# A change to a kernel

A Trainium2 kernel in raw Bass. Each change is traced through the code before it is run; then its result is given, and at the end why.

## The inputs

The reference program's inputs, by name, type and shape:

~~~text
x: float32 [2, 256, 128]
ctx_1024: float32 [2, 512, 128]
mask_BxSxS2_bk1: bool [2, 256, 512]
L0_attn_ln1_g: float32 [128]
L0_attn_ln1_b: float32 [128]
L0_attn_ln_g: float32 [128]
L0_attn_ln_b: float32 [128]
L0_attn_w1_w: float32 [128, 128]
L0_attn_w1_b: float32 [128]
L0_attn_v1_w: float32 [128, 128]
L0_attn_v1_b: float32 [128]
L0_attn_w2_w: float32 [128, 128]
L0_attn_w2_b: float32 [128]
L0_attn_conv_w: float32 [128, 1, 3]
L0_attn_dt_w: float32 [128, 128]
L0_attn_dt_b: float32 [128]
L0_attn_Bp_w: float32 [128, 16]
L0_attn_Bp_b: float32 [16]
L0_attn_Cp_w: float32 [128, 16]
L0_attn_Cp_b: float32 [16]
L0_attn_A_log: float32 [128, 16]
L0_attn_D_p: float32 [128]
L0_attn_ln2_g: float32 [128]
L0_attn_ln2_b: float32 [128]
L0_attn_ff1_w: float32 [128, 384]
L0_attn_ff1_b: float32 [384]
L0_attn_ff2_w: float32 [384, 128]
L0_attn_ff2_b: float32 [128]
L0_xattn_cos: float32 [512, 32]
L0_xattn_sin: float32 [512, 32]
L0_xattn_ln_lat_g: float32 [128]
L0_xattn_ln_lat_b: float32 [128]
L0_xattn_ln_ctx_g: float32 [128]
L0_xattn_ln_ctx_b: float32 [128]
L0_xattn_Wq: float32 [128, 1024]
L0_xattn_Wkv: float32 [128, 2048]
L0_xattn_Wo: float32 [1024, 128]
L0_xattn_bo: float32 [128]
L0_ffn_router_w: float32 [8, 128]
L0_ffn_expert_w1: float32 [8, 512, 128]
L0_ffn_expert_w2: float32 [8, 128, 512]
L1_attn_Wd_q_w: float32 [128, 64]
L1_attn_Wd_q_b: float32 [64]
L1_attn_Wu_q_w: float32 [64, 128]
L1_attn_Wu_q_b: float32 [128]
L1_attn_Wq_r_w: float32 [64, 128]
L1_attn_Wq_r_b: float32 [128]
L1_attn_Wk_r_w: float32 [128, 128]
L1_attn_Wk_r_b: float32 [128]
L1_attn_Wd_kv_w: float32 [128, 64]
L1_attn_Wd_kv_b: float32 [64]
L1_attn_Wu_k_w: float32 [64, 128]
L1_attn_Wu_k_b: float32 [128]
L1_attn_Wu_v_w: float32 [64, 128]
L1_attn_Wu_v_b: float32 [128]
L1_attn_Wo_w: float32 [128, 128]
L1_attn_Wo_b: float32 [128]
L1_xattn_Wq: float32 [128, 16, 8]
L1_xattn_bq: float32 [16, 8]
L1_xattn_Wk: float32 [128, 16, 8]
L1_xattn_bk: float32 [16, 8]
L1_xattn_Wv: float32 [128, 16, 8]
L1_xattn_bv: float32 [16, 8]
L1_xattn_Wo: float32 [16, 8, 128]
L1_xattn_bo: float32 [128]
L1_ffn_gate_w: float32 [32, 128]
L1_ffn_e_bias: float32 [32]
L1_ffn_up_w: float32 [32, 64, 128]
L1_ffn_down_w: float32 [32, 128, 64]
L1_ffn_shared_up_w: float32 [256, 128]
L1_ffn_shared_down_w: float32 [128, 256]
~~~

## The kernel

This version passes the check below. Parts that the changes do not touch are left out, as marked.

~~~python
from contextlib import ExitStack
import numpy as np
from concourse import mybir
P = 128
D = 128
B, T = 2, 256
N = B * T
NJ = N // P
CS = 512
NC_TILES = B * CS // P
STATE = 16
GD = P // STATE
NG = D // GD
H = 16
# ... lines 15 to 44 left out
def program(nc, a, out):
# ... lines 46 to 48 left out
    with ctx:
# ... lines 50 to 116 left out
        xT = sb("xT", [P, N])
# ... lines 118 to 215 left out
        S = {k: sem(k) for k in (
# ... lines 217 to 219 left out
            "spread_d", "spread_x", "dA_done", "dBx_done", "scan_done", "hC_done", "y_ps",
# ... lines 221 to 226 left out
            "cdown_ps", "cdown_done", "qk_ps", "qk_done", "va_ps", "va_done",
            "kx_ps", "kx_done", "vx_ps", "vx_done", "mask_done",
            "g1_ps", "g1_exp", "cmb_done", "cmbT_ps", "cms_done", "up1_ps", "relu_done", "cb_ps",
            "h1_done", "sq_done", "y1_ps", "ones",
            "scratch", "x_stack", "x_zero0", "x_zero1", "fours_pool", "fours_dve", "fours_act", "nm_ps", "ones_col", "sel_k", "a_k_parts",
            "x_k_parts")}
        for L in "ax":
            for k in ("q_parts", "spread_ps", "spread", "smax_ps",
                      "redmax", "mT_ps", "nm_done", "nm_stack0", "nm_stack1", "s_ps", "e_exp",
                      "e_used", "o_sb",
                      "oT_ps", "o_norm", "aT_ps", "aT_done", "y_ps"):
                S[f"{L}_{k}"] = sem(f"{L}_{k}")
        def tiles_of(name):
            return NC_TILES if name == "ctx" else NJ // B if name in HALVES else NJ
        def normed_tiles(name, j=None):
            tiles = [tiles_of(n) for n in NORMS[:NORMS.index(name) + 1]]
            return sum(tiles) if j is None else sum(tiles[:-1]) + j + 1
        def own(eng, chain):
            count = [0]
            def link(ins, beside=None):
                count[0] += 1
                at = count[0]
                ins.then_inc(chain, 1)
                if beside:
                    beside()
                eng.wait_ge(chain, at)
            return link
        ORDER = ([(0, 0), (0, 1), (1, 0), (1, 1), (2, 0), (3, 0), (2, 1), (3, 1)]
                 + [(q, i) for i in (2, 3) for q in range(4)])
        QUADS = ([(0, 0, 1), (0, 0, 2), (0, 1, 1), (0, 1, 2), (1, 0, 1), (0, 2, 1), (1, 1, 1), (1, 2, 1)]
                 + [(0, 2, 2)] + [(1, i, 2) for i in range(PARTS)]
                 + [(kind, i, q) for q in (3, 0) for kind in range(2) for i in range(PARTS)])
        QUAD_SEMS = {1: ("second_quads", 1), 2: ("late_quads", 1), 3: ("second_quads", 2), 0: ("late_quads", 2)}
# ... lines 260 to 266 stand in the diff
        def heads_of(L, k):
            b, i = divmod(k, H // GROUP[L])
            return b, GROUP[L] * i
        def row_steps(L):
            return 2 * GROUP[L] * KEYS[L] // 512
        def row_of(L, m):
            k, i = divmod(m, row_steps(L))
            b, h = heads_of(L, k)
            return b, i % 2, h + i // 2 * (512 // KEYS[L])
        def first_slots(L):
            slots = []
            for m in range(AHEAD[L]):
# ... lines 279 to 285 stand in the diff
            slots, m, last = [], AHEAD[L], groups(L)
            k = sum(kind == "max" for kind, _ in first_slots(L))
            for n in range(B * (H // 4) * KEYS[L] // P):
# ... lines 289 to 300 stand in the diff
            first = first_slots(L)
            cycle = FIRST_BANKS[L]
            banks = [cycle[i % len(cycle)] for i in range(len(first))]
            if L == "x":
                banks[-2:] = [6, 7]
            return ([(None, s, bank) for s, bank in zip(first, banks)]
                    + [(n, s, 6 + i % 2) for i, (n, s) in enumerate(later_slots(L))])
        def first_banks(L):
            return [(s, bank) for n, s, bank in placed_slots(L) if n is None]
        def slots_beside(L, n):
            return [(s, bank) for at, s, bank in placed_slots(L) if at == n]
        def before_in_bank(L, slot):
            placed = placed_slots(L)
            at = [s for _, s, _ in placed].index(slot)
            same = [s for n, s, bank in placed[:at] if bank == placed[at][2]]
            return same[-1] if same else None
        UP1 = (2, 3, 0, 1)
        FF_BANKS = (0, 3, 5)
        K_FIRST = 9
        def key_banks(n):
            return ((6, 7), (6, 7), (4, 3), (1, 2), (6, 7), (4, 3), (6, 7), (5, 2))[n] if n < 8 else (7, 6)
        NU = (SH + C1) // 2
        def hidden(b, u):
            return hsh[:, b, :] if u == 0 else hh[:, b, u - 1, :]
        UNITS = [(x, None) for x in range(E0 // 2)] + [(x, b) for b in range(B) for x in range(E0 // 2, E0)]
        NU0, WHOLE = len(UNITS), E0 // 2
        def tiles0(k):
            b = UNITS[k][1]
            return range(NJ) if b is None else range(2 * b, 2 * b + 2)
        def cols0(k):
            b = UNITS[k][1]
            return slice(0, N) if b is None else slice(b * T, (b + 1) * T)
        def ups0(k):
            return F0 * k if k <= WHOLE else F0 * WHOLE + F0 // 2 * (k - WHOLE)
        def up_bank0(k, c):
            return (F0 * k + c) % 3 if k < WHOLE else (1, 0)[c]
        def hidden0(k, c):
            return eh0[:, k % 2, c, :] if k < WHOLE else eh0_half[:, k % 2, c, :]
        def down_bank0(k):
            return 5 + k % 2 if k < WHOLE else (5, 2)[k % 2]
        def pair(bank, i):
            return ps[:, bank, i * T:(i + 1) * T]
        FRONT = ({"xT": pair(4, 0), "cdown": pair(4, 1), "kr": pair(6, 0), "ks": pair(6, 1),
                  "ku": pair(3, 0), "qr": pair(7, 0), "qs": pair(7, 1), "qu": pair(4, 0)},
                 {"xT": pair(5, 0), "cdown": pair(5, 1), "kr": pair(0, 0), "ks": pair(0, 1),
                  "ku": pair(7, 0), "qr": pair(6, 0), "qs": pair(6, 1), "qu": pair(5, 0)})
        def spread_bank(n):
            return (6, 3)[n % 2] if n < H // 2 else (3, 6)[n % 2]
        NM0 = {"a": 0, "x": groups("a")}
        def half(t, b):
            return t[:, b * NJ // B:(b + 1) * NJ // B, :].rearrange("p j d -> p (j d)")
# ... lines 352 to 359 stand in the diff
            at = k * T if CHAIN_BANKS[L][b] == (7, 7) else 0
            return ps[:, CHAIN_BANKS[L][b][k], at:at + T]
# ... lines 362 to 370 stand in the diff
            sp.wait_ge(S[f"x_zero{half}"], 2 - half)
            for c in range(PARTS * PARTS):
                sp.dma_start(ks["x"][DH * c:DH * c + DH, heads, :],
                             scr_kx[P // 2 * half:P // 2 * half + P // 2, c // PARTS, :]
                             .rearrange("(h d) t -> d h t", d=DH)).then_inc(S["x_stack"], 16)
            sp.dma_start(ks["x"][STACK:ROWS, heads, :], ones_rows[:, heads, :]
                         ).then_inc(S["x_stack"], 16)
        @block.sync
        def _(sp):
            sp.dma_start(x[:], a["x"]).then_inc(ld["x"], 16)
            sp.dma_start(rowv[:], a["rowv"].partition_broadcast(P)).then_inc(ld["rowv"], 16)
            sp.dma_start(vec[:], a["vec"]).then_inc(ld["vec"], 16)
            sp.dma_start(ident[:], a["ident"]).then_inc(ld["ident"], 16)
            sp.dma_start(w_mix[:], a["w_mix"]).then_inc(ld["mix"], 16)
            sp.dma_start(sel_g[:], a["sel_g"]).then_inc(ld["sel"], 16)
            sp.dma_start(sel_y[:], a["sel_y"]).then_inc(ld["sel"], 16)
            sp.dma_start(cx[:], a["cx"]).then_inc(ld["cx"], 16)
            sp.dma_start(w_ff[:], a["w_ff"]).then_inc(ld["ff"], 16)
            sp.dma_start(w_x1[:], a["w_x1"]).then_inc(ld["x1"], 16)
            sp.dma_start(rope0[:], a["rope0"]).then_inc(ld["rope0"], 16)
            sp.dma_start(w_x0[:], a["w_x0"]).then_inc(ld["x0"], 16)
            sp.dma_start(neg_i[:], a["neg_i"]).then_inc(ld["mask"], 16)
            sp.dma_start(w_r0[:], a["w_r0"]).then_inc(ld["e0"], 16)
            sp.dma_start(w_a1[:], a["w_a1"]).then_inc(ld["a1"], 16)
            sp.dma_start(w_u1[:], a["w_u1"]).then_inc(ld["a1"], 16)
            sp.dma_start(rope1[:], a["rope1"]).then_inc(ld["a1"], 16)
            sp.dma_start(w_g1[:], a["w_g1"]).then_inc(ld["e1"], 16)
            sp.dma_start(w_sh[:], a["w_sh"]).then_inc(ld["e1"], 16)
            sp.dma_start(eb[:], a["eb"].partition_broadcast(P)).then_inc(ld["e1"], 16)
            for kind, i, q in QUADS:
                name, turn = QUAD_SEMS[q]
                if turn == 2:
                    sp.wait_ge(S[name], 16 * 2 * PARTS)
# ... lines 404 to 448 left out
        def _(pool):
# ... lines 450 to 557 left out
            def minus_parts(L, k):
                m, done = k % 2, S[f"{L}_nm_done"]
                src, parts = nm[0:GROUP[L], m, :], nmp[0:GROUP[L], m, :, :]
# ... lines 561 to 563 left out
                nc.gpsimd.tensor_copy(parts[:, 0, :], src).then_inc(done, 1)
                pool.wait_ge(done, PARTS * k + 1)
                link(nc.gpsimd.tensor_tensor(src, src, parts[:, 0, :], ALU.subtract))
                nc.gpsimd.tensor_copy(parts[:, 1, :], src).then_inc(done, 1)
                pool.wait_ge(done, PARTS * k + 2)
                nc.gpsimd.tensor_tensor(parts[:, 2, :], src, parts[:, 1, :], ALU.subtract
# ... lines 570 to 611 left out
        def _(act):
            link = own(act, act_own)
            def to_cols(dst, bank, ready, done, scale=None, bias=None, n=1):
                act.wait_ge(S[ready], n)
# ... lines 616 to 627 left out
            to_cols(xT[:], 0, "xT_ps", "xT_done", v("ln_g"), v("ln_b"), 1)
# ... lines 629 to 659 left out
            def evac0(c, kind):
# ... lines 661 to 666 left out
                elif kind in ("v0", "v1"):
# ... lines 668 to 684 left out
            to_cols(xT[:], 0, "xT_ps", "xT_done", v("ln2_g"), v("ln2_b"), 2)
# ... lines 686 to 690 left out
            to_cols(xT[:], 0, "xT_ps", "xT_done", v("lat_g"), v("lat_b"), 3)
# ... lines 692 to 709 left out
            to_cols(xT[:], 0, "xT_ps", "xT_done", n=4)
# ... lines 711 to 721 left out
            def front_cols(b):
                act.wait_ge(S["xT_ps"], 5 + b)
                nc.scalar.activation(xT[:, b * T:(b + 1) * T], FRONT[b]["xT"], ACT.Copy
# ... lines 725 to 748 left out
                nc.scalar.activation(ex1[:, n % 3, :].rearrange("p (r n) -> p r n", r=2),
                                     ps[:, 2 * (n % 2):2 * (n % 2) + 2, :], ACT.Exp, scale=scale
                                     ).then_inc(S[f"{L}_e_exp"], 1)
            def attend_a():
                def spread(n):
                    kind, b, f = SPREADS[n]
                    act.wait_ge(S["a_spread_ps"], n + 1)
                    bank = spread_bank(n)
                    four = ps[:, bank:bank + 2, :].rearrange("p a (h t) -> p (a h) t", h=2)
                    if kind == "q":
                        ins = nc.scalar.activation(qs[:, b, 4 * f:4 * f + 4, :], four, ACT.Copy)
                    else:
                        ins = nc.scalar.activation(ks["a"][:, 4 * f:4 * f + 4, b * T:(b + 1) * T], four,
                                                   ACT.Identity, bias=ones_col[:])
                    ins.then_inc(S["a_spread"], 1)
                act.wait_ge(S["ones_col"], 1)
                gather_four(0)
                for n in range(6):
                    spread(n)
                front_cols(1)
                spread(6)
                spread(7)
                front_latent(1)
                minus_max("a", 0, dict(first_banks("a"))["max", 0])
                set_table(ACT.Exp)
                gather_four(1)
                for n in range(8, 16):
                    spread(n)
                minus_max("a", 1, dict(first_banks("a"))["max", 1])
                for n in range(B * (H // 4) * KEYS["a"] // P):
                    exp_late("a", n)
                    for (kind, i), bank in slots_beside("a", n - 1) if n else ():
                        if kind == "max":
# ... lines 782 to 788 stand in the diff
                act.wait_ge(S["x_spread_ps"], n + 1)
                nc.scalar.activation(qs[:, b, h:h + 2, :],
                                     ps[:, bank, :].rearrange("p (h t) -> p h t", h=2), ACT.Copy
                                     ).then_inc(S["x_spread"], 1)
            def minus_max(L, k, bank):
                act.wait_ge(S[f"{L}_mT_ps"], k + 1)
                if k >= 2:
                    act.wait_ge(S[f"{L}_nm_done"], PARTS * (k - 1))
                nc.scalar.activation(nm[0:GROUP[L], k % 2, :], ps[0:GROUP[L], bank, 0:T], ACT.Copy,
                                     scale=-1.0).then_inc(S["nm_ps"], 1)
            def attend_x():
                for n in spreads_x(-1):
                    spread_x(n, 4 + n % 2)
                for (kind, i), bank in slots_beside("x", None):
                    if kind == "max":
                        minus_max("x", i, bank)
                        continue
                    for n in spreads_x(i):
                        spread_x(n, 4 + n % 2)
                    if i == SECOND["xT"]:
# ... lines 809 to 814 stand in the diff
                    if n == BESIDE["x"]["aT"] + 1:
                        attended_cols("x", 0)
                    if n == BESIDE["x"]["xT"] + 1:
                        half_cols("x", 0)
                    if n == BESIDE["x"]["router"] + 1:
                        gate_exp(0)
            def attended_cols(L, b):
                act.wait_ge(S[f"{L}_aT_ps"], b + 1)
                nc.scalar.activation(aoT1[:, b * T:(b + 1) * T], chain(L, b, 0), ACT.Copy
                                     ).then_inc(S[f"{L}_aT_done"], 1)
            def half_cols(L, b):
                act.wait_ge(S["xT_ps"], 7 + 2 * "ax".index(L) + b)
                nc.scalar.activation(xT[:, b * T:(b + 1) * T], chain(L, b, 0), ACT.Copy
                                     ).then_inc(S["xT_done"], 1)
            def gate_exp(b):
                act.wait_ge(S["g1_ps"], b + 1)
                nc.scalar.activation(lg1[:, 0, 2 * b:2 * b + 2],
                                     chain("x", b, 1)[:, 0:2 * E1].rearrange("p (j e) -> p j e", j=2),
                                     ACT.Exp, scale=-1.0).then_inc(S["g1_exp"], 1)
            def relu(b, u):
                i = NU * b + u
                act.wait_ge(S["up1_ps"], i + 1)
                nc.scalar.activation(rl[:, i % 4, :], ps[:, UP1[i % 4], :], ACT.Relu
                                     ).then_inc(S["relu_done"], 1)
            def square(b, u):
                i = NU * b + u
                act.wait_ge(S["relu_done"], i + 1)
                nc.scalar.activation(hidden(b, u), rl[:, i % 4, :], ACT.Square
                                     ).then_inc(S["sq_done"], 1)
            attend_a()
            attend_x()
            for u in range(NU):
                relu(0, u)
                if u == 0:
                    attended_cols("x", 1)
                if u == XT_AFTER:
                    half_cols("x", 1)
# ... lines 852 to 860 left out
        def _(dve):
# ... lines 862 to 886 left out
            def split(src, parts, rest, done, before=0, op=None, by=None):
                if op is None:
                    nc.vector.tensor_copy(parts[0], src).then_inc(done, 1)
                    dve.wait_ge(done, before + 1)
                    link(nc.vector.tensor_tensor(rest, src, parts[0], ALU.subtract))
                else:
                    nc.vector.tensor_scalar(parts[0], src, by, None, op).then_inc(done, 1)
                    dve.wait_ge(done, before + 1)
                    link(nc.vector.scalar_tensor_tensor(rest, src, by, parts[0], op, ALU.subtract))
                nc.vector.tensor_copy(parts[1], rest).then_inc(done, 1)
                dve.wait_ge(done, before + 2)
                nc.vector.tensor_tensor(parts[2], rest, parts[1], ALU.subtract).then_inc(done, 1)
# ... lines 899 to 960 left out
            for s in range(NG):
                dve.wait_ge(S["spread_x"], s + 1)
# ... lines 963 to 993 left out
            def add_and_norm(bank, ready, n, res, name, meanwhile=None):
                dve.wait_ge(S[ready], n)
# ... lines 996 to 1131 left out
            def row_max(L, m, bank):
                b, q, h = row_of(L, m)
                heads = 512 // KEYS[L]
# ... lines 1135 to 1157 left out
            def kept(L, n):
                nk = KEYS[L] // P
                if n % nk == nk - 1:
                    i = n // nk
                    b, g = divmod(i, H // 4)
                    dve.wait_ge(S[f"{L}_e_used"], n + 1)
                    nc.vector.tensor_copy(og[:, g, b * T:(b + 1) * T], ps[:, 4 + i % 2, 0:T]
                                          ).then_inc(S[f"{L}_o_sb"], 1)
            def a_summed(b):
                dve.wait_ge(S["a_y_ps"], b + 1)
                dve.wait_ge(S["res_ready"], 4)
                link(nc.vector.tensor_tensor(half(summed, b), chain("a", b, 1),
                                             half(resid, b), ALU.add))
                statistics(f"post3_{b}", summed[:, 2 * b:2 * b + 2, :])
            def a_scaled(b):
                scaled(f"post3_{b}", summed[:, 2 * b:2 * b + 2, :], x[:, 2 * b:2 * b + 2, :])
            def attend_a():
                for (kind, i), bank in slots_beside("a", None):
                    if kind != "row":
                        continue
                    row_max("a", i, bank)
                    if i == 1:
                        front_scaled(1)
                    if i == 7:
                        rotated(1, "k")
                        rotated(1, "q")
                        gather_four("qa", 1, 0)
                dve.wait_ge(S["va_ps"], 1)
                dve.wait_ge(S["ones"], 2)
                nc.vector.tensor_tensor(
                    values_of("a"), ps[:, 0, :].rearrange("p (j h d) -> p j h d", j=NJ, h=H),
                    rv4("Wu_v_b").rearrange("p j (h d) -> p j h d", h=H), ALU.add
                ).then_inc(S["va_done"], 1)
                for n in range(B * (H // 4) * KEYS["a"] // P):
                    for (kind, i), bank in slots_beside("a", n):
                        if kind == "row":
# ... lines 1194 to 1204 stand in the diff
                dve.wait_ge(S["qk_ps"], 13 + b)
                split(chain("a", b, 1), [parts1["qx"][:, i, cols] for i in range(3)],
                      cv[:, 0, cols], S["x_q_parts"], PARTS * b, ALU.add, v("bq"))
                gather_four("qx", b, 0)
            def attend_x(factor):
                for (kind, i), bank in slots_beside("x", None):
                    if kind == "row":
                        row_max("x", i, bank)
                        if i == SECOND["xT"]:
                            a_scaled(1)
                        if i == SECOND["parts"]:
                            query_parts(1)
                for n in range(B * (H // 4) * KEYS["x"] // P):
                    for (kind, i), bank in slots_beside("x", n):
                        if kind == "row":
                            row_max("x", i, bank)
                    kept("x", n)
                    if n == TURNED["x"]:
                        normed_rows("x", 0, factor)
                    if n == BESIDE["x"]["y"]:
                        x_summed(0)
                        x_scaled(0)
                    router = n - BESIDE["x"]["router"] - 2
                    if router == 0:
                        scored(0)
                    if router == 1:
                        grouped(0)
                    if router == 2:
                        picked(0)
                    if router == 3:
                        weighed(0)
                normed_rows("x", 1, factor)
# ... lines 1237 to 1292 left out
            def weighed(b):
                J = slice(2 * b, 2 * b + 2)
                link(nc.vector.scalar_tensor_tensor(lg1[:, 0, J], sel1[:, 1, J, 0:E1], 0.5 * FAR,
                                                    lg1[:, 2, J], ALU.is_ge, ALU.mult))
                link(nc.vector.tensor_reduce(den0[:, 0, J], lg1[:, 0, J], AX.X, ALU.add))
                link(nc.vector.tensor_scalar(den0[:, 0, J], den0[:, 0, J], 1e-20, None, ALU.add))
                link(nc.vector.reciprocal(den0[:, 1, J], den0[:, 0, J]))
                nc.vector.scalar_tensor_tensor(
                    cmb[:, J], lg1[:, 0, J], 2.5,
                    den0[:, 1, J].rearrange("p (j o) -> p j o", o=1).broadcast_to([P, 2, E1]),
                    ALU.mult, ALU.mult).then_inc(S["cmb_done"], 1)
            def spread_weights(b):
                cols, bank = slice(b * T, (b + 1) * T), (5, 7)[b]
                dve.wait_ge(S["cmbT_ps"], b + 1)
                got = ps[0:E1, bank, 0:T]
                link(nc.vector.tensor_copy(cmp_[:, 0, cols], got))
                link(nc.vector.tensor_tensor(cmf[:, 1, cols], got, cmp_[:, 0, cols], ALU.subtract))
                link(nc.vector.tensor_copy(cmp_[:, 1, cols], cmf[:, 1, cols]))
                link(nc.vector.tensor_tensor(cmp_[:, 2, cols], cmf[:, 1, cols], cmp_[:, 1, cols],
                                             ALU.subtract))
                for i in range(PARTS):
                    ins = nc.vector.tensor_copy(cms[E1 * i:E1 * (i + 1), cols], cmp_[:, i, cols])
                ins.then_inc(S["cms_done"], 1)
            def gated(b, u):
                i, k = NU * b + u, (NU - 1) * b + u - 1
                dve.wait_ge(S["cb_ps"], k + 1)
                dve.wait_ge(S["sq_done"], i + 1)
                nc.vector.tensor_tensor(hidden(b, u), ps[:, 6 - k % 2, :], hidden(b, u), ALU.mult
                                        ).then_inc(S["h1_done"], 1)
            def y_summed(b):
                dve.wait_ge(S["y1_ps"], b + 1)
                link(nc.vector.tensor_tensor(half(summed, b), ps[:, ACC[b], 0:T], half(x, b), ALU.add))
                statistics(f"post5_{b}", summed[:, 2 * b:2 * b + 2, :])
# ... lines 1326 to 1332 stand in the diff
            x_summed(1)
            gated(0, 1)
            x_scaled(1)
            for u in (2, 3):
                gated(0, u)
            scored(1)
            grouped(1, (4, 5, 6))
            picked(1, (7, 8))
            weighed(1)
            spread_weights(1)
            for u in (1, 2):
                gated(1, u)
            y_summed(0)
            for u in (3, 4):
                gated(1, u)
            y_scaled(0)
            for u in range(5, NU):
                gated(1, u)
            y_summed(1)
            y_scaled(1)
        @block.tensor
        def _(pe):
            def mm(o, lhsT, rhs, start=True, stop=True, shared=False):
                return nc.tensor.matmul(o, lhsT, rhs, start=start, stop=stop, skip_group_check=shared)
            def idle_work(bank, n):
                for _ in range(n):
                    mm(ps[:, bank, 0:P], ident[:], ident[:])
            def to_cols(bank, src, done, norm=None):
                for j in range(NJ):
                    if norm:
                        pe.wait_ge(norm_out, normed_tiles(norm, j))
                    ins = nc.tensor.transpose(ps[:, bank, j * P:(j + 1) * P], src[:, j, :], ident[:])
                ins.then_inc(S[done], 1)
# ... lines 1366 to 1376 left out
            mm(ps[:, 1, :], w_mix[:, 0, :], xT[:]).then_inc(S["w1_ps"], 1)
            mm(ps[:, 2, :], w_mix[:, 1, :], xT[:]).then_inc(S["v1_ps"], 1)
# ... lines 1379 to 1411 left out
            def first_spread(kind, s):
# ... lines 1413 to 1416 left out
                ins.then_inc(S[("spread_d", "spread_x")[kind]], 1)
# ... lines 1418 to 1425 left out
            for s, (q, i) in enumerate(ORDER):
# ... lines 1427 to 1434 left out
                mm(ps[:, 2 + s % 2, :], sel_g[:, i, :], quads[:, 1, q, :]
                   ).then_inc(S["spread_x"], 1)
# ... lines 1437 to 1453 left out
            for c in range(FF):
                if c == 1:
                    pe.wait_ge(S["k0_mul"], 6)
                mm(ps[:, FF_BANKS[c], :], w_ff[:, c, :], xT[:]).then_inc(S["ff_ps"], 1)
# ... lines 1458 to 1505 left out
            mm(ps[:, 3, :], w_x0[:, 0, 3, :], xT[:]).then_inc(S["q0_ps"], 1)
# ... lines 1507 to 1513 left out
            for n in range(4 * NPAIR):
                c, u = divmod(n, 4)
                later = K_FIRST + c
                if c + 1 < NPAIR and u == 0:
                    pe.wait_ge(S["k0_mul"], 2 * later)
                    mm(ps[:, 6, :], w_x0[:, c + 1, 3, :], xT[:]).then_inc(S["q0_ps"], 1)
                elif c + 1 < NPAIR and u == 1:
                    keys0(later, (0,))
                elif c + 1 < NPAIR and u == 2:
                    pe.wait_ge(S["q0_done"], c + 2)
                    keys0(later, (1,))
                elif c + 1 == NPAIR:
# ... lines 1526 to 1557 left out
            for j in range(NJ):
                ins = mm(ps[:, 4, j * E0:(j + 1) * E0], xT[:, j * P:(j + 1) * P], w_r0[:])
            ins.then_inc(S["r0_ps"], 1)
            def up0(k, cs=()):
                expert = UNITS[k][0]
                for c in cs if cs else range(F0 if k < WHOLE else F0 // 2):
# ... lines 1564 to 1567 left out
                    if k < WHOLE:
                        ins = mm(ps[:, bank, :], w_up0[:, expert, c * P:(c + 1) * P], xT[:])
                    else:
                        for i in range(2):
                            ins = mm(pair(bank, i), w_up0[:, expert, (2 * c + i) * P:(2 * c + i + 1) * P],
                                     xT[:, cols0(k)])
# ... lines 1574 to 1587 left out
            def front_cols(b):
                for q in range(2):
                    pe.wait_ge(norm_out, normed_tiles(f"post2_{b}", q))
                    ins = nc.tensor.transpose(FRONT[b]["xT"][:, q * P:(q + 1) * P],
                                              x[:, 2 * b + q, :], ident[:])
                ins.then_inc(S["xT_ps"], 1)
            def front_products(b):
                pe.wait_ge(ld["a1"], 48)
                pe.wait_ge(S["xT_done"], 5 + b)
                rhs = xT[:, b * T:(b + 1) * T]
# ... lines 1598 to 1615 left out
            def spread_a(n):
# ... lines 1617 to 1620 left out
                        pe.wait_ge(S[f"fours_{who}"], PARTS * at if who == "pool" else at)
                if n == 0:
                    pe.wait_ge(S["sel_k"], PARTS)
                    pe.wait_ge(S["qk_done"], 2)
                if n == H // 2:
                    pe.wait_ge(S["a_spread"], n)
                elif n >= 2:
                    pe.wait_ge(S["a_spread"], n - 1)
                if n == H // 2 + 1:
                    pe.wait_ge(S["qk_done"], 4)
                for r in range(4):
                    dst = pair(spread_bank(n) + r // 2, r % 2)
                    if kind == "q":
                        ins = mm(dst, sel_s[:, r, :], fours[:, f, b * T:(b + 1) * T])
                    else:
                        ins = mm(dst, sel_k[:, r, :], fours_k[:, f, b * T:(b + 1) * T])
                ins.then_inc(S["a_spread_ps"], 1)
            up0(0)
            for k in range(NU0 - 3):
                up0(k + 1)
                down0(k)
            front_cols(0)
            up0(NU0 - 2, (0,))
            front_products(0)
            up0(NU0 - 2, (1,))
            latent_products(0)
            down0(NU0 - 3)
            up0(NU0 - 1)
            down0(NU0 - 2)
            pe.wait_ge(ld["sel_s"], 32)
            spread_a(0)
            down0(NU0 - 1)
            def used(L, slot):
# ... lines 1654 to 1659 stand in the diff
                b, q, h0 = row_of(L, m)
                j = 2 * b + q
                if L == "a":
                    pe.wait_ge(S["a_spread"], max(SPREADS.index((kind, b, h0 // 4)) for kind in "kq") + 1)
                else:
                    pe.wait_ge(S["x_spread"], H // 2 * b + h0 // 2 + 1)
                for h in range(512 // KEYS[L]):
                    ins = mm(ps[:, bank, h * KEYS[L]:(h + 1) * KEYS[L]],
                             qs[:, b, h0 + h, q * P:(q + 1) * P],
                             ks[L][:, h0 + h, b * KEYS[L]:(b + 1) * KEYS[L]])
                ins.then_inc(S[f"{L}_smax_ps"], 1)
            def max_cols(L, k, bank):
                b, h0 = heads_of(L, k)
                pe.wait_ge(S[f"{L}_redmax"], (k + 1) * row_steps(L))
                for q in range(2):
                    ins = nc.tensor.transpose(ps[0:GROUP[L], bank, q * P:(q + 1) * P],
                                              mx[L][:, 2 * b + q, h0:h0 + GROUP[L]], ident[:])
                ins.then_inc(S[f"{L}_mT_ps"], 1)
            def spread_x(n, bank):
                b, u = divmod(n, H // 2)
                f, i = divmod(u, 2)
                if f:
                    pe.wait_ge(S["fours_pool"], PARTS * (GATHERED["pool"].index(("qx", b, f)) + 1))
                else:
                    pe.wait_ge(S["fours_dve"], GATHERED["dve"].index(("qx", b, 0)) + 1)
                for r in range(2):
                    ins = mm(ps[:, bank, r * T:(r + 1) * T], sel_s[:, 2 * i + r, :],
                             fours[:, f, b * T:(b + 1) * T])
                ins.then_inc(S["x_spread_ps"], 1)
            def fill_slot(L, slot, bank, idle=0):
                kind, i = slot
                before = before_in_bank(L, slot)
                if before:
                    used(L, before)
# ... lines 1694 to 1699 stand in the diff
                nk = KEYS[L] // P
                b, g, k = n // (4 * nk), n // nk % 4, n % nk
                if n >= 2:
                    pe.wait_ge(S[f"{L}_e_exp"], n - 1)
                group = (16 * b + 4 * g) // GROUP[L]
                if k == 0 and 4 * g % GROUP[L] == 0:
                    pe.wait_ge(S[f"{L}_nm_stack{group % 2}"], 16 * PARTS * (group // 2 + 1))
                for r in halves:
                    bank = 2 * (n % 2) + r
                    for i in range(2):
                        h = 4 * g + 2 * r + i
                        ins = mm(ps[:, bank, i * T:(i + 1) * T],
                                 ks[L][:, h, b * KEYS[L] + k * P:b * KEYS[L] + (k + 1) * P],
                                 qs[:, b, h, :], L == "a" or i == 0, L == "a", L == "x")
                    if L == "x":
                        for i in range(2):
                            ins = mm(ps[:, bank, i * T:(i + 1) * T], neg_i[:], mk[:, b, k, :],
                                     False, i == 1, True)
                if 1 in halves:
                    ins.then_inc(S[f"{L}_s_ps"], 1)
            def values(L, n):
                nk = KEYS[L] // P
                b, g, k = n // (4 * nk), n // nk % 4, n % nk
                i = n // nk
                pe.wait_ge(S[f"{L}_e_exp"], n + 1)
                if k == 0 and i >= 2:
                    pe.wait_ge(S[f"{L}_o_sb"], i - 1)
                for r in range(4):
                    ins = mm(ps[32 * r:32 * r + 32, 4 + i % 2, 0:T],
                             v1[L][:, b * nk + k, 2 * DH * (4 * g + r):2 * DH * (4 * g + r) + 32],
                             ex1[:, n % 3, r * T:(r + 1) * T],
                             k == 0, k == nk - 1)
                ins.then_inc(S[f"{L}_e_used"], 1)
            def out_rows(L, b, gs):
                if b == 0:
                    used(L, ("max", groups(L) - 1))
                elif L == "x":
# ... lines 1737 to 1759 left out
            def half_cols(L, b):
                name = f"post{3 + 'ax'.index(L)}_{b}"
                for q in range(2):
                    pe.wait_ge(norm_out, normed_tiles(name, q))
                    ins = nc.tensor.transpose(chain(L, b, 0)[:, q * P:(q + 1) * P],
                                              x[:, 2 * b + q, :], ident[:])
                ins.then_inc(S["xT_ps"], 1)
            def queries(b):
                pe.wait_ge(S["xT_done"], 7 + b)
                mm(chain("a", b, 1), w_x1[:, 0, :], xT[:, b * T:(b + 1) * T]
                   ).then_inc(S["qk_ps"], 1)
            def attend_a():
                total = B * (H // 4) * KEYS["a"] // P
# ... lines 1773 to 1775 left out
                for slot, bank in slots_beside("a", None):
                    if slot == ("row", 8):
                        idle_work(2, 8)
                        for n in (8, 9, 10, 11):
                            spread_a(n)
                    fill_slot("a", slot, bank, 1 if slot in (("row", 0), ("row", 1), ("row", 8)) else 0)
                    if slot == ("row", 1):
                        spread_a(5)
                    if slot == ("row", 3):
                        front_cols(1)
                        spread_a(6)
                    if slot == ("row", 5):
                        spread_a(7)
                    if slot == ("row", 6):
                        front_products(1)
                    if slot == ("max", 0):
                        latent_products(1)
                    if slot in (("row", 9), ("row", 11), ("row", 13)):
                        spread_a(12 + (slot[1] - 9) // 2)
                spread_a(15)
                values_a()
                for slot, bank in slots_beside("a", None)[-2:]:
                    used("a", slot)
                pe.wait_ge(S["va_done"], 1)
                pe.wait_ge(S["a_spread"], len(SPREADS))
                logits("a", 0)
                for n in range(total):
                    if n + 1 < total:
                        logits("a", n + 1)
                    for slot, bank in slots_beside("a", n):
                        fill_slot("a", slot, bank)
                    if n == TURNED["a"]:
                        out_rows("a", 0, range(H // 4))
                    if n == BESIDE["a"]["aT"]:
# ... lines 1810 to 1823 stand in the diff
                pe.wait_ge(S["a_o_sb"], 2 * (H // 4))
                for n in spreads_x(-1):
                    spread_x(n, 4 + n % 2)
                pe.wait_ge(S["mask_done"], 2)
                pe.wait_ge(S["vx_done"], 2)
                pe.wait_ge(S["x_stack"], 2 * 16 * (PARTS * PARTS + 1))
                for slot, bank in slots_beside("x", None):
                    fill_slot("x", slot, bank, 1)
                    if slot[0] == "row":
                        for n in spreads_x(slot[1]):
                            pe.wait_ge(S["x_spread"], n - 1)
                            spread_x(n, 4 + n % 2)
                        if slot[1] == SECOND["xT"]:
                            half_cols("a", 1)
# ... lines 1838 to 1844 stand in the diff
                    for slot, bank in beside[:1]:
                        fill_slot("x", slot, bank)
                    if n + 1 < total:
                        logits("x", n + 1, (0,))
                    for slot, bank in beside[1:2]:
                        fill_slot("x", slot, bank)
                    if n + 1 < total:
                        logits("x", n + 1, (1,))
                    for slot, bank in beside[2:]:
                        fill_slot("x", slot, bank)
                    if n == TURNED["x"]:
                        out_rows("x", 0, range(H // 4))
                    if n == total - 2:
                        pe.wait_ge(S["xT_done"], 9)
                        pe.wait_ge(S["g1_exp"], 1)
                        out_rows("x", 1, range(H // 4 - 1))
                    if n == BESIDE["x"]["aT"]:
                        attended_cols("x", 0)
                    if n == BESIDE["x"]["y"]:
                        attended_rows("x", 0)
                    if n == BESIDE["x"]["xT"]:
                        half_cols("x", 0)
                    if n == BESIDE["x"]["router"]:
                        router(0)
                    values("x", n)
                out_rows("x", 1, (H // 4 - 1,))
                up1(0, 0)
                up1(0, 1)
                weights_cols(0)
                attended_cols("x", 1)
                up1(0, 2)
                attended_rows("x", 1)
            def router(b):
                pe.wait_ge(ld["e1"], 80)
                pe.wait_ge(S["xT_done"], 9 + b)
                for q in range(2):
                    j = 2 * b + q
                    ins = mm(chain("x", b, 1)[:, q * E1:(q + 1) * E1], xT[:, j * P:(j + 1) * P], w_g1[:])
                ins.then_inc(S["g1_ps"], 1)
            def up1(b, u):
# ... lines 1885 to 1887 left out
                for k in range(2):
                    m = 2 * u + k
                    w = w_sh[:, m, :] if m < SH else w_up1[:, m - SH, :]
                    ins = mm(ps[:, UP1[i % 4], k * T:(k + 1) * T], w, xT[:, b * T:(b + 1) * T])
# ... lines 1892 to 1932 left out
            half_cols("x", 1)
# ... lines 1934 to 1936 left out
            router(1)
# ... lines 1938 to 2055 left out
~~~

## The check

Each version is built for the chip and then run in the instruction-level simulator with its race detector on. The run must end, and the outputs must be finite and agree with the reference within bounds. A version can fail by a data race, a semaphore race, a deadlock, NaN or inf, wrong values, a read of memory that it has not written, or a refusal by the build. The simulator fills memory that was never written with NaN and refuses most reads of bytes that still belong to an earlier tile.

## Change 1, to the kernel above

~~~diff
--- before.py
+++ after.py
@@ -260,7 +260,7 @@
         SUMMED = ((0, 2, 4, 5), (1, 3, 6, 7), (8, 9, 10, 11), (12, 13, 14, 15))
         KEYS = {"a": T, "x": CS}
         GROUP = {"a": 8, "x": 4}
-        AHEAD = {"a": 16, "x": 18}
+        AHEAD = {"a": 16, "x": 14}
         FIRST_BANKS = {"a": (1, 2), "x": (6, 7, 2, 3)}
         def groups(L):
             return B * H // GROUP[L]
@@ -279,7 +279,7 @@
                 slots.append(("row", m))
                 if L == "a" and (m + 1) % row_steps(L) == 0:
                     slots.append(("max", m // row_steps(L)))
-                if L == "x" and m % row_steps(L) == 1 and m > 1:
+                if L == "x" and m % row_steps(L) == 0 and m:
                     slots.append(("max", m // row_steps(L) - 1))
             return slots
         def later_slots(L):
@@ -289,12 +289,14 @@
                 ready = k < last and (k + 1) * row_steps(L) <= m
                 if L == "a" and ready:
                     slots.append((n, ("max", k)))
-                rate = 3 if not ready and (L == "x" or n < 2) else 2
+                rate = 3 if not ready and (n >= H // 2 if L == "x" else n < 2) else 2
                 for i in range(m, min(m + rate, last * row_steps(L))):
                     slots.append((n, ("row", i)))
                 m += rate
                 if L == "x" and ready:
                     slots.append((n, ("max", k)))
+                if L == "x" and n < H // 2:
+                    slots.append((n, ("spread", H // 2 + n)))
                 k += ready
             return slots
         def placed_slots(L):
@@ -352,8 +354,8 @@
         ACC = (4, 3)
         def first_in(L, banks):
             return [s for n, s, bank in placed_slots(L) if n is None and bank in banks][-1]
-        TURNED = {"a": 9, "x": 19}
-        BESIDE = {"a": {"aT": 11, "y": 12}, "x": {"aT": 20, "y": 21, "xT": 24, "router": 25}}
+        TURNED = {"a": 8, "x": 19}
+        BESIDE = {"a": {"aT": 10, "y": 11, "xT": 14}, "x": {"aT": 20, "y": 21, "xT": 24, "router": 25}}
         TURNED_BANKS = {"a": ((6, 7), (0, 1)), "x": ((6, 7), (6, 7))}
         CHAIN_BANKS = {"a": ((6, 7), (0, 1)), "x": ((6, 7), (7, 7))}
         def chain(L, b, k):
@@ -362,9 +364,9 @@
         def spreads_x(m):
             if m < 0:
                 return [0, 1]
-            return [m - 2] if 8 <= m < AHEAD["x"] else [2 + m // 2] if m % 2 else []
+            return [2 + m // 2] if m % 2 and m < H - 4 else []
         XT_AFTER, ROUTER_AFTER = 6, 7
-        SECOND = {"xT": 1, "q": 3, "parts": 5}
+        SECOND = {"xT": 1, "q": 4, "parts": 8}
         block = ctx.enter_context(nc.Block())
         def stack_x(sp, half):
             heads = slice(HB * half, HB * half + HB)
@@ -782,7 +784,8 @@
                             minus_max("a", i, bank)
                     if n == BESIDE["a"]["aT"] + 1:
                         attended_cols("a", 0)
-                half_cols("a", 0)
+                    if n == BESIDE["a"]["xT"]:
+                        half_cols("a", 0)
                 attended_cols("a", 1)
             def spread_x(n, bank):
                 b, h = divmod(2 * n, H)
@@ -809,6 +812,9 @@
                         half_cols("a", 1)
                 for n in range(B * (H // 4) * KEYS["x"] // P):
                     exp_late("x", n)
+                    for (kind, i), bank in slots_beside("x", n):
+                        if kind == "spread":
+                            spread_x(i, bank)
                     for (kind, i), bank in slots_beside("x", n - 1) if n else ():
                         if kind == "max":
                             minus_max("x", i, bank)
@@ -1194,11 +1200,12 @@
                             row_max("a", i, bank)
                     if n == BESIDE["a"]["y"] + 1:
                         a_summed(0)
-                    if n == B * (H // 4) * KEYS["a"] // P - 1:
+                    if n == BESIDE["a"]["y"] + 2:
                         a_scaled(0)
                     kept("a", n)
                     if n == TURNED["a"]:
                         normed_rows("a", 0, 1.0)
+                query_parts(0)
                 normed_rows("a", 1, 1.0)
             def query_parts(b):
                 cols = slice(b * T, (b + 1) * T)
@@ -1326,7 +1333,6 @@
             def y_scaled(b):
                 scaled(f"post5_{b}", summed[:, 2 * b:2 * b + 2, :], normed[:, 2 * b:2 * b + 2, :])
             attend_a()
-            query_parts(0)
             a_summed(1)
             attend_x(1.0 / float(np.sqrt(np.float32(DH))))
             spread_weights(0)
@@ -1654,6 +1660,8 @@
                 kind, i = slot
                 if kind == "row":
                     pe.wait_ge(S[f"{L}_redmax"], i + 1)
+                elif kind == "spread":
+                    pe.wait_ge(S["x_spread"], i + 1)
                 else:
                     pe.wait_ge(S["nm_ps"], NM0[L] + i + 1)
             def rows(L, m, bank):
@@ -1694,6 +1702,8 @@
                 if kind == "row":
                     idle_work(bank, idle)
                     rows(L, i, bank)
+                elif kind == "spread":
+                    spread_x(i, bank)
                 else:
                     max_cols(L, i, bank)
             def logits(L, n, halves=(0, 1)):
@@ -1810,14 +1820,16 @@
                         attended_cols("a", 0)
                     if n == total - 1:
                         out_rows("a", 1, range(H // 4 - 1))
+                    if n == BESIDE["a"]["xT"]:
+                        half_cols("a", 0)
+                    if n == BESIDE["a"]["xT"] + 1:
+                        queries(0)
                     values("a", n)
                     if n == BESIDE["a"]["y"]:
                         attended_rows("a", 0)
             def attend_x():
                 total = B * (H // 4) * KEYS["x"] // P
-                half_cols("a", 0)
                 out_rows("a", 1, (H // 4 - 1,))
-                queries(0)
                 attended_cols("a", 1)
                 attended_rows("a", 1)
                 idle_work(2, 8)
@@ -1838,7 +1850,7 @@
                         if slot[1] == SECOND["q"]:
                             queries(1)
                 logits("x", 0)
-                pe.wait_ge(S["x_spread"], H)
+                pe.wait_ge(S["x_spread"], H // 2)
                 used("x", first_in("x", (2, 3)))
                 for n in range(total):
                     beside = slots_beside("x", n)
~~~

### Trace

1. The hunks in order.
   - `AHEAD["x"]` 18→14.
   - `first_slots`: x's max slot moves from `m % 8 == 1` to `m % 8 == 0`.
   - `later_slots`: x takes rate 3 only when n ≥ 8, and n < 8 gains a `("spread", 8 + n)` slot. Both land in banks 6/7.
   - `TURNED["a"]` 9→8, and BESIDE a becomes aT 10, y 11, xT 14. The x entries keep 19, 20, 21, 24, 25.
   - `spreads_x` covers fewer n; SECOND q is 4 and parts is 8.
   - ACT: `half_cols("a", 0)` moves inside the a loop, and a spread loop is added in the x loop.
   - DVE: `a_scaled(0)` and `query_parts(0)` come earlier.
   - PE: `used` and `fill_slot` handle spread; `half_cols("a", 0)` and `queries(0)` move to n = 14 and 15; the wait on `x_spread` drops from 16 to 8.

2. Constants. `row_steps("a")` = 2·8·256/512 = 8 and `row_steps("x")` = 2·4·512/512 = 8. `groups` is 4 for a and 8 for x. The a loop has 16 trips and the x loop 32; x has 64 rows in all.

3. First x slots. Rows 0..7 take banks 6,7,2,3,6,7,2,3; row 8 takes 6, max 0 takes 7, rows 9 and 10 take 2 and 3, row 11 takes 6, and the last two, rows 12 and 13, are set to 6 and 7. Is a bank reused before its reader is done? `before_in_bank` finds the previous slot of that bank and `used` waits on `x_redmax` or `nm_ps` for it. Row 12 in bank 6 waits for `x_redmax` 12, that is row 11. Max 0 needs `x_redmax` 8; rows 0..7 precede it. Closed.

4. Spreads in the first part. `spreads_x(-1)` gives 0 and 1; m = 1,3,5,7,9,11 give 2,3,4,5,6,7; m = 13 fails `m < 12`. That is eight spreads, and ACT walks the same list, so `pe.wait_ge(S["x_spread"], H // 2)` is reachable. The later ones are 8 + n for n = 0..7, eight more. Row 32, the first of batch 1, needs `x_spread` 8·1 + 0 + 1 = 9, and appears at n = 8 (step 7), after spread 15 was issued. ACT drains spread 8 + n in trip n, after `exp_late(n)`, whose logits PE issued earlier. That count closes.

5. The moved a chain. a's later slots start at m = 16, k = 2: n = 0 and 1 take 3 rows each (m = 22), n = 2 takes 2 (24), n = 3 has max 2 (26), then 28, 30, 32 after n = 6, and n = 7 has max 3. Does `out_rows("a", 0)` at n = 8 wait for something not yet issued? `used("a", ("max", 3))` needs `nm_ps` 4; max 3 was issued at n = 7, and ACT takes it after `exp_late("a", 8)`, whose logits PE issued at n = 7. Closed.

6. `half_cols("a", 0)` on PE at n = 14 needs post3_0 from `a_scaled(0)`, which DVE runs at n = 13 before `kept(13)`. `a_summed(0)` at n = 12 needs `a_y_ps` 1, issued by PE at the end of n = 11. ACT's `half_cols` at n = 14 waits `xT_ps` 7, which PE makes before `values("a", 14)`. `queries(0)` at n = 15 waits `xT_done` 7, and writes bank 7's half only after `a_summed(0)` read it, since the norm follows that read. `query_parts(0)` then waits `qk_ps` 13, reachable. For b = 1, `queries(1)` at row 4 precedes DVE's wait at row 8. The gather order on DVE rests on GATHERED, left out.

7. Later x slots by hand, m = 14, k = 1.
   - n = 0: rows 14,15 and spread 8.
   - n = 1: 16 ≤ 16, so rows 16,17, max 1, spread 9; k = 2.
   - n = 2, 3, 4: m = 20, 22, 24.
   - n = 5: max 2, m = 26, k = 3. n = 6, 7: m = 28, 30.
   - n = 8: rate 3, rows 30,31,32, m = 33. n = 9: max 3, m = 35.
   - n = 10, 11: 38, 41. n = 12: max 4, 43. n = 13, 14: 46, 49. n = 15: max 5, 51.
   - n = 16, 17: 54, 57. n = 18: max 6, m = 59, k = 7.
   - n = 19: 56 + 8 = 64 ≤ 59 fails; rows 59,60,61, m = 62. n = 20: rows 62,63, m = 65.
   - n = 21: 64 ≤ 65, so max 7.

   The old numbers, from m = 18 and k = 2 with rate 3 throughout when not ready, reach m = 64 after n = 16 and put max 7 at n = 17.

8. Does any event fixed by trip number need max 7 earlier than 21? `TURNED["x"]` is still 19, and PE runs `if n == TURNED["x"]: out_rows("x", 0, range(H // 4))`. That function opens with `if b == 0: used(L, ("max", groups(L) - 1))`, so the slot is `("max", 7)`, and `used` executes `pe.wait_ge(S["nm_ps"], NM0[L] + i + 1)` = 4 + 7 + 1 = 12. With the old order, max 7 was issued at n = 17, two trips before.

9. Can `nm_ps` reach 12 there? The printed increment is in `minus_max`, once per group: 4 from a and then x's. For x's group 7 ACT first does `act.wait_ge(S["x_mT_ps"], 8)`, and the eighth increment comes from `max_cols("x", 7)` on PE, placed in trip 21. At trip 19 PE has issued max 0..6, so `nm_ps` can stand at 4 + 7 = 11 at most. PE's wait for 12 sits on its own queue ahead of the instruction that would lead to 12. Rows 62 and 63, which max 7 also needs through `x_redmax` 64, are behind it as well. The Trainium skill names an unsatisfiable set of semaphore waits as a kernel-level cause of hangs.

10. Could the hang be avoided by schedule? No: the wait and the transposes that feed it are both on PE in program order, and the engine carries explicit waits. ACT would stall on `x_mT_ps` or on `x_e_exp`'s inputs soon after, and DVE with it.

11. Weighing. Steps 3 to 6 show no fault in the printed lines; bank 6/7 reuse after the new spread slots goes through `used` with `x_spread` i + 1. Step 9 is certain on every schedule: PE waits in trip 19 for a group maximum that it issues only in trip 21. The forecast is a deadlock in `attend_x`, `nm_ps` stuck at 11 against 12.

Verdict before the run: it deadlocks (chance of passing: 3 in 100).

### Result

The version deadlocked.

~~~text
DeadlockException: Deadlock detected!
simulate(): machine quiescent with 23 timeline(s) still parked — deadlock:
  core 0 I-1325: parked on SemWait { wait: SyncWait { sync_type: semaphore, id: 238, ant_name: Some("x_spread_ps"), wait_mode: sem_ge_imm, wait_value: Some(11), wait_reg: None }, receive_overhead_ns: 8 }
  core 0 I-210: parked on SemWait { wait: SyncWait { sync_type: semaphore, id: 243, ant_name: Some("x_nm_done"), wait_mode: sem_ge_imm, wait_value: Some(4), wait_reg: None }, receive_overhead_ns: 0 }
  core 0 I-2396: parked on SemWait { wait: SyncWait { sync_type: semaphore, id: 240, ant_name: Some("x_smax_ps"), wait_mode: sem_ge_imm, wait_value: Some(19), wait_reg: None }, receive_overhead_ns: 7 }
  core 0 I-4486: parked on SemWait { wait: SyncWait { sync_type: semaphore, id: 214, ant_name: Some("nm_ps"), wait_mode: sem_ge_imm, wait_value: Some(6), wait_reg: None }, receive_overhead_ns: 12 }
[cut]
~~~

## Trying a fix

The printed message, cut after four entries, shows PE at `nm_ps` 6, ACT at `x_spread_ps` 11 and DVE at `x_smax_ps` 19. `used` asks 4 + 1 + 1 = 6 for ("max", 1). That slot lies in bank 7 and ("row", 18), first in trip 2, takes the same bank. ACT's trip 2 runs the added loop first, so `spread_x(10)` waits for 11 ahead of `minus_max("x", 1)`. PE issues spread 10 only after row 18: a cycle, which step 4 missed. ACT must take trip n - 1's maximum before trip n's spread; moving the added loop keeps the placement. Steps 8 and 9 hold too: max 7 is issued in trip 21, so `TURNED["x"]` needs at least 21, with "aT" and "y" after it.

~~~diff
--- before.py
+++ after.py
@@ -355,6 +355,6 @@
         def first_in(L, banks):
             return [s for n, s, bank in placed_slots(L) if n is None and bank in banks][-1]
-        TURNED = {"a": 8, "x": 19}
-        BESIDE = {"a": {"aT": 10, "y": 11, "xT": 14}, "x": {"aT": 20, "y": 21, "xT": 24, "router": 25}}
+        TURNED = {"a": 8, "x": 21}
+        BESIDE = {"a": {"aT": 10, "y": 11, "xT": 14}, "x": {"aT": 22, "y": 23, "xT": 24, "router": 25}}
         TURNED_BANKS = {"a": ((6, 7), (0, 1)), "x": ((6, 7), (6, 7))}
         CHAIN_BANKS = {"a": ((6, 7), (0, 1)), "x": ((6, 7), (7, 7))}
@@ -813,10 +813,10 @@
                 for n in range(B * (H // 4) * KEYS["x"] // P):
                     exp_late("x", n)
+                    for (kind, i), bank in slots_beside("x", n - 1) if n else ():
+                        if kind == "max":
+                            minus_max("x", i, bank)
                     for (kind, i), bank in slots_beside("x", n):
                         if kind == "spread":
                             spread_x(i, bank)
-                    for (kind, i), bank in slots_beside("x", n - 1) if n else ():
-                        if kind == "max":
-                            minus_max("x", i, bank)
                     if n == BESIDE["x"]["aT"] + 1:
                         attended_cols("x", 0)
~~~

ACT's trip 2 now needs only logits 2 and max 1, both issued in PE's trip 1, before it asks for spread 10. Max 7 precedes `out_rows` in trip 21, and ACT takes it in trip 22. "xT" 24 follows `x_scaled(0)` in trip 23, and router steps still end at trip 30. The left-out pool order and exact waits are the remaining risk, with a race hidden by the deadlock; a pass looks likely. Chance of passing: 84 in 100.

The patched version passed the check.

The run confirms the build, the values and the absence of a deadlock or reported race; the patched version was not run on a chip. The loop swap cures the cycle. The new "x" numbers put `out_rows`, `attended_cols` and `attended_rows` of batch 0 two trips later. Neither hunk was tested alone. The forecast's "needs only" passes over `exp_late`, whose waits are left out.

## Why change 1 failed

The first rule comes from the code and the message: where two engines walk one slot list and a bank's reuse waits for its last reader, the reading engine must take the older slot before it waits for a slot that is filled only after that reuse. Spread 9 shows the limit: it is newer than max 1, but PE issues it ahead of row 18, so ACT may wait for it in trip 1 and take max 1 in trip 2, as the patched version does. Before the change x's loop held no spread slots: all sixteen spreads were walked in the first part, so `minus_max` had nothing of the kind ahead of it.

The second rule comes from the code: a trip number fixed in `TURNED` must not precede the trip that issues the maximum its `out_rows` waits for. Before the change max 7 fell in trip 17, two trips before 19.

The kernel would hang on a chip too, since the same waits block there; the Trainium skill's page "Debugging Trainium Hangs" lists unsatisfiable semaphore waits as a cause.

The trace in hindsight. The forecast reached the outcome by a wrong cause. Step 9's wait is a second, later fault that the code shows and this run never met; the patched version moves `out_rows` to trip 21 for it.

Step 4 counted the spreads but not ACT's order against `minus_max` in the same trip, so its "That count closes" is false, and so is "ACT drains spread 8 + n in trip n" from n = 2 on. Step 11 is false in "`nm_ps` stuck at 11 against 12": PE stopped in trip 2, where the count stands at 5 against 6. Also false there are "Steps 3 to 6 show no fault in the printed lines" and "Step 9 is certain on every schedule": the cycle in trip 2 keeps PE from ever reaching trip 19.

To carry over. When a new kind of slot is added to a schedule that two engines walk, walk each engine's own order in one trip and check that neither waits on the new slot before doing work that is needed by a bank reuse which the other issues ahead of that slot.
